# A change to a kernel

A Trainium2 kernel in raw Bass. Each change is traced through the code before it is run; then its result is given, and at the end why.

## The inputs

From the reference program:

~~~python
kernel_name = 'mk_conv_seq_d2_conv_nchw256_r2_a0c261'
~~~

The reference program's inputs, by name, type and shape:

~~~text
x: float32 [8, 128, 64, 64]
L0_conv_sa_wq: float32 [128, 128]
L0_conv_sa_wk: float32 [128, 128]
L0_conv_sa_wv: float32 [128, 128]
L0_conv_sa_wf: float32 [128, 128]
L0_conv_sa_bf: float32 [128]
L0_conv_ca_wq: float32 [128, 128]
L0_conv_ca_wk: float32 [128, 128]
L0_conv_ca_wv: float32 [128, 128]
L0_conv_ca_wf: float32 [128, 128]
L0_conv_ca_bf: float32 [128]
L0_conv_ln_self_g: float32 [128]
L0_conv_ln_self_b: float32 [128]
L0_conv_ln_cross_g: float32 [128]
L0_conv_ln_cross_b: float32 [128]
L0_conv_ffn_w1: float32 [128, 512]
L0_conv_ffn_b1: float32 [512]
L0_conv_ffn_w2: float32 [512, 128]
L0_conv_ffn_b2: float32 [128]
L0_conv_ln_out_g: float32 [128]
L0_conv_ln_out_b: float32 [128]
L1_conv_weight: float32 [128, 128, 3, 3]
L1_conv_gamma: float32 [128]
L1_conv_beta: float32 [128]
~~~

## The kernel

This version passes the check below. Parts that the changes do not touch are left out, as marked.

~~~python
from contextlib import ExitStack
from collections import namedtuple
import concourse.bass as bass
from concourse import mybir
ALU = mybir.AluOpType
ACT = mybir.ActivationFunctionType
AX = mybir.AxisListType
F32 = mybir.dt.float32
F16 = mybir.dt.float16
BF16 = mybir.dt.bfloat16
IMAGES, C, H, W = 8, 128, 64, 64
WIN = 8
TOK = WIN * WIN
HEADS = 8
DH = C // HEADS
STRIPS = H // WIN
SW = WIN * W
PAIRS = SW // (2 * TOK)
# ... lines 19 to 24 left out
DF = 512
FB = DF // C
# ... lines 27 to 33 left out
PER = STRIPS // 2
Unit = namedtuple("Unit", "kind half par no pairs body crosses image i")
def attention_conv(nc, x, wq, wk, wv, wf, bias_rows, gains, shifts, b1, w1, w2, convw, bn, consts, out):
    with ExitStack() as ctx:
        def sb(name, shape, dt=F32):
            return ctx.enter_context(nc.sbuf_tensor(name, shape, dt))
        def bank(name):
            return ctx.enter_context(nc.psum_tensor(name, [128, 512], F32))
        def sem(name):
            return ctx.enter_context(nc.semaphore(name))
        self_out = nc.dram_tensor("self_out", (IMAGES * STRIPS, C, SW), F32, kind="Internal").ap()
        ffn_out = nc.dram_tensor("ffn_out", (IMAGES, C, H * W), F32, kind="Internal").ap()
        wq_sb, wk_sb, wv_sb, wf_sb = (sb(n, [128, 2, C]) for n in ("wq_sb", "wk_sb", "wv_sb", "wf_sb"))
        w1_sb = sb("w1_sb", [128, DF])
        w2_sb = sb("w2_sb", [128, FB, C])
# ... lines 49 to 53 left out
        ident = sb("ident", [128, 128])
# ... lines 55 to 57 left out
        ones2 = sb("ones2", [2, 128], F16)
        brow_f = sb("brow_f", [1, 3 * C])
        brow_hi = sb("brow_hi", [1, 3 * C], F16)
        brow_lo = sb("brow_lo", [1, 3 * C], F16)
        brow = sb("brow", [2, 3, PAIRS, C], F16)
        half_neg = sb("half_neg", [128, PAIRS])
        eps = sb("eps", [128, PAIRS])
        xself = sb("xself", [128, 2, SW])
        xcross = sb("xcross", [128, 2, SW])
        xpatch = sb("xpatch", [128, 2, SW])
# ... lines 68 to 74 left out
        vb = sb("vb", [128, 2, PAIRS * 4, VC])
        negmax = sb("negmax", [128, 2, 8], BF16)
        negmax_b = sb("negmax_b", [128, 2, 8, TOK], BF16)
        prob = sb("prob", [128, 2, 512])
        rden = sb("rden", [128, 2, 4, 2])
        onorm = sb("onorm", [128, 2, PAIRS, C])
        oT = sb("oT", [128, SW])
        stats = sb("stats", [128, PAIRS, 6])
        mv = sb("mv", [128, PAIRS, 2])
# ... lines 84 to 89 stand in the diff
        low_out = sb("low_out", [128, LT])
        kvpad = sb("kvpad", [128, KP, KP])
        xf = sb("xf", [128, SW])
        hid = sb("hid", [128, FB, SW])
        x2 = sb("x2", [128, 2, SW])
        smap = sb("smap", [128, MAP, MAP], BF16)
        yconv = sb("yconv", [128, IMAGES * H * W], F16)
        ystats = sb("ystats", [128, IMAGES * STRIPS, 6])
# ... lines 98 to 106 stand in the diff
        s_xcross = [sem("s_xcross0"), sem("s_xcross1")]
        s_self_stored = [sem("s_self_stored0"), sem("s_self_stored1")]
        s_x2_stored = [sem("s_x2_stored0"), sem("s_x2_stored1")]
# ... lines 110 to 115 left out
        s_rstd = sem("s_rstd")
        s_rstd2 = sem("s_rstd2")
# ... lines 118 to 121 left out
        s_qhi = sem("s_qhi")
        s_qm_hi = sem("s_qm_hi")
        s_qm_lo = sem("s_qm_lo")
# ... lines 125 to 130 stand in the diff
        s_var = sem("s_var")
        s_aggr = sem("s_aggr")
        s_gather = sem("s_gather")
        s_xn = sem("s_xn")
        s_xt = sem("s_xt")
        s_xt_out = sem("s_xt_out")
        s_max = sem("s_max")
        s_neg = sem("s_neg")
        s_negb = sem("s_negb")
        s_s = sem("s_s")
        s_prob = sem("s_prob")
        s_pv = sem("s_pv")
        s_rden = sem("s_rden")
        s_on = sem("s_on")
        s_hid = sem("s_hid")
        s_relu = sem("s_relu")
        s_y2 = sem("s_y2")
        s_stats2 = sem("s_stats2")
        s_mv2 = sem("s_mv2")
        s_var2 = sem("s_var2")
        s_xn2 = sem("s_xn2")
        s_xt2 = sem("s_xt2")
        s_x2 = sem("s_x2")
        s_sign = sem("s_sign")
# ... lines 155 to 168 left out
        def pair_at(units, n):
            for u in units:
                if u is None or n < u.pairs:
                    return None if u is None else (u, n)
                n -= u.pairs
        def head(do, u, low):
            if low is not None and u.kind == "cross":
                do("apply", low)
                do("spread", low)
                do("pad_low", low)
                low = None
            do("gather", u)
# ... lines 181 to 210 stand in the diff
                    if unit_of is not None:
                        for stage in tables[unit_of.kind][distance].get(k, ((), (), ()))[place]:
                            if stage != "conv":
                                do(stage, unit_of)
                            elif not narrow and not (type(unit_of.i) is int and unit_of.i + unit_of.half == 0):
                                do("conv", unit_of, unit_of.i * 2 + (unit_of.half - 1))
                            elif narrow and unit_of.half == 1:
                                do("conv", unit_of, unit_of.i)
            for k in range(u.pairs):
                nxt = pair_at((u, after), k + 1)
                over = pair_at((u, after), k + 2)
                ends(k, 0)
                if nxt:
                    do("scores", *nxt)
                if over:
                    do("rough", *over)
# ... lines 227 to 237 stand in the diff
            def body(i):
                units = units_at(i)
                earlier = units_at(i - 1)[-2:] if not (type(i) is int and i == 0) else [None, None]
                later = units_at(i + 1)[0] if not (type(i) is int and i == PER - 1) else None
# ... lines 242 to 246 left out
            with fori(0, PER - 2) as i:
                body(i + 1)
            body(PER - 1)
            return units_at(PER - 1)[-2:]
        def finish(do, older, last, low):
            if last.kind == "self":
                for stage in ("turn", "project", "apply", "spread", "pool"):
                    do(stage, last)
# ... lines 255 to 268 stand in the diff
                return
# ... lines 270 to 283 stand in the diff
            do("scores", low, 0)
            do("rough", low, 1)
            end()
            do("scores", low, 1)
            end()
            do("weigh", low, 0)
            end()
            do("weigh", low, 1)
            if last.kind == "cross":
# ... lines 293 to 298 stand in the diff
            if last.kind == "cross":
                do("conv", last, STRIPS - 1)
        def walk(fori, do):
            per_image = 2 * STRIPS + 1
            older, last = strips_of_image(do, fori, None, lambda i: [
                unit("self", h, h, i * 2 + h, i, 0, 0, i) for h in range(2)])
            low = unit("low", 0, 0, STRIPS, 0, 0, 0, 0)
            finish(do, older, last, low)
            with fori(0, IMAGES - 1) as n:
                def pairs_of_units(i):
                    no = n * per_image + (i * 4 + (STRIPS + 1))
                    bc = n * PER + i
                    return [unit("self" if u % 2 == 0 else "cross", u // 2, u % 2, no + u,
                                 bc + PER if u % 2 == 0 else bc, bc * 2 + u // 2, n, i) for u in range(4)]
                low = unit("low", 0, 0, n * per_image + STRIPS, n, n * STRIPS, n, 0)
                older, last = strips_of_image(do, fori, low, pairs_of_units)
                finish(do, older, last, unit("low", 0, 0, n * per_image + (3 * STRIPS + 1), n + 1,
                                             n * STRIPS + STRIPS, n, 0))
            low = unit("low", 0, 0, (IMAGES - 1) * per_image + STRIPS, IMAGES - 1, (IMAGES - 1) * STRIPS,
                       IMAGES - 1, 0)
            older, last = strips_of_image(do, fori, low, lambda i: [
                unit("cross", h, h, i * 2 + (h + STRIPS + 1 + (IMAGES - 1) * per_image), i + (IMAGES - 1) * PER,
                     (i + (IMAGES - 1) * PER) * 2 + h, IMAGES - 1, i) for h in range(2)])
            finish(do, older, last, None)
        def convolved(u):
            if type(u.image) is int:
                return u.image * STRIPS + (2 * PER - 2 if type(u.i) is int and u.i * 2 + u.half == STRIPS - 1 else u.i)
            if type(u.i) is int and u.i == 0:
                return u.image * STRIPS
            return u.image * STRIPS + (u.i * 2 + (u.half - 1))
        def telling(stages):
            return lambda stage, *what: stages[stage](*what) if stage in stages else None
        def loads_after(u):
            if u.kind == "low" or (type(u.no) is int and u.no < 2):
                return None
            narrow = type(u.image) is int
            if type(u.i) is int and u.i == 0:
                return u.no - (1 if narrow else 2)
            return u.no - (1 if narrow else 3)
        def step(u):
            return PAIRS // u.pairs
        def pair_no(u, k):
            return u.no * PAIRS + k * step(u)
        def query_source(u):
            return xlow[:, :] if u.kind == "low" else (xself if u.kind == "self" else xcross)[:, u.half, :]
        def key_source(u):
            return xpatch[:, u.half, :] if u.kind == "cross" else query_source(u)
        def which(u):
            return 1 if u.kind == "cross" else 0
        block = ctx.enter_context(nc.Block())
        setup_loads = []
        for m in range(2):
            setup_loads += [(wq_sb[:, m, :], wq[m]), (wk_sb[:, m, :], wk[m]), (wv_sb[:, m, :], wv[m])]
            setup_loads += [(wf_sb[64 * h2:64 * h2 + 64, m, :], wf[m][h2]) for h2 in range(2)]
        setup_loads += [
            (w1_sb[:, :], w1), (w2_sb[:, :, :], w2.rearrange("(b f) n -> f b n", b=FB)), (b1_sb[:, :], b1),
            (gain[:, :], gains), (shift[:, :], shifts), (bn_sb[:, :], bn), (ident[:, :], consts[:, 0:128]),
            (headmask[:, :], consts[:, 128:132]), (half_neg[:, :], consts[:, 132:136]),
            (eps[:, :], consts[:, 264:268]),
            (ones2_f[:, :], consts[0:2, 136:264]), (brow_f[:, :], bias_rows),
            (hid[:, 0:3, :].rearrange("p a b -> p (a b)")[:, 0:TAPS * C], convw)]
        @block.sync
        def _(sp):
            for to, src in setup_loads:
                sp.dma_start(to, src).then_inc(s_setup, 16)
            sp.wait_ge(s_prep_v, 2)
            for r in range(PAIRS):
                for part, src in ((0, brow_hi), (1, brow_lo)):
                    sp.dma_start(brow[part:part + 1, :, r, :],
                                 src[:, :].rearrange("p (a c) -> p a c", a=3)).then_inc(s_brow, 16)
# ... lines 369 to 375 stand in the diff
                if u.kind == "cross":
                    sp.wait_ge(s_self_stored[u.half], u.body * 16 + 16)
                    sp.dma_start(xcross[:, u.half, :], self_out[strip, :, :].rearrange("a c t -> (a c) t")
                                 ).then_inc(s_xcross[u.half], 16)
            walk(nc.sync.Fori, telling({"queries": load_tokens}))
            for h in range(2):
                sp.wait_ge(s_x2_stored[h], 16 * IMAGES * PER)
            def chunk(dram, image, q):
                return dram[bass.ds(image, 1), :, q * CHUNK:(q + 1) * CHUNK].rearrange("a c t -> (a c) t")
            def load(image, q):
                sp.wait_ge(s_last_out[q], image * 16)
                sp.dma_start(lastx[:, q, :], chunk(ffn_out, image, q)).then_inc(s_last_in[q], 16)
            def store(image, q):
                sp.wait_ge(s_sum, image * CHUNKS + q + 1)
                sp.dma_start(chunk(out, image, q), lastx[:, q, :]).then_inc(s_last_out[q], 16)
            for q in range(CHUNKS):
                load(0, q)
            with nc.sync.Fori(0, IMAGES - 1) as i:
# ... lines 394 to 400 left out
            for q in range(CHUNKS):
                sp.wait_ge(s_last_out[q], 16 * IMAGES)
        @block.tensor
        def _(pe):
            mm = nc.tensor.matmul
            def project(u, kind):
                w = (wq_sb if kind == "q" else wk_sb)[:, which(u), :]
                src = (query_source(u) if kind == "q" else key_source(u)).rearrange(
# ... lines 409 to 414 left out
                last.then_inc(s_q if kind == "q" else s_k, 1)
            def project_q(u):
                if u.kind == "self":
                    pe.wait_ge(s_xself_in[u.half], u.body * 16 + 16)
                elif u.kind == "cross":
# ... lines 420 to 422 left out
                pe.wait_ge(s_proj_free, u.no * 3)
                project(u, "q")
            def project_k(u):
                if u.kind == "cross":
                    pe.wait_ge(s_xpatch, u.body * 2 + (u.half + 1))
                pe.wait_ge(s_proj_free, u.no * 3 + 1)
                project(u, "k")
            def project_v(u):
                pe.wait_ge(s_proj_free, u.no * 3 + 2)
                src = key_source(u)
                for p in range(u.pairs):
                    last = mm(ps_proj[:, C * p:C * p + C], src[:, C * p:C * p + C], wv_sb[:, which(u), :],
                              start=True, stop=True, skip_group_check=True)
                last.then_inc(s_v, 1)
            def rough_scores(u, k):
                if k == 0:
                    pe.wait_ge(s_qm_hi, u.no + 1)
                    pe.wait_ge(s_khi, u.no + 1)
                for j in range(4):
                    a = (j // 2) * u.pairs + k
                    last = mm(ps_max[:, 128 * j:128 * j + 128],
                              qm_hi[:, u.par, a, 2 * (j % 2):2 * (j % 2) + 2, :].rearrange("p h t -> p (h t)"),
                              ks_hi[:, u.par, a, :, :].rearrange("p w t -> p (w t)"),
# ... lines 446 to 452 stand in the diff
                for g in range(2):
                    a = g * u.pairs + k
                    for n, (kk, qq) in enumerate(((ks_hi, qm_hi), (ks_hi, qm_lo), (ks_lo, qm_hi))):
                        mm(ps[:, 256 * g:256 * g + 256], kk[:, u.par, a, :, :].rearrange("p w t -> p (w t)"),
                           qq[:, u.par, a, :, :].rearrange("p h t -> p (h t)"),
                           start=(g == 0 and n == 0), stop=False, skip_group_check=True)
                pe.wait_ge(s_negb, pair_no(u, k) + step(u))
                for j in range(4):
                    last = mm(ps[:, 128 * j:128 * j + 128],
                              negmax_b[:, k % 2, 2 * j:2 * j + 2, :].rearrange("p w t -> p (w t)"),
                              identb[:, :], start=False, stop=True, skip_group_check=True)
                last.then_inc(s_s, step(u))
            def weigh(u, k):
                if k == 0:
                    pe.wait_ge(s_proj_free, u.no * 3 + 3)
                pe.wait_ge(s_prob, pair_no(u, k) + step(u))
                pe.wait_ge(s_on, pair_no(u, k))
                for j in range(4):
                    last = mm(ps_o[:, VC * j:VC * j + VC], prob[:, k % 2, 128 * j:128 * j + 128],
                              vb[:, u.par, 4 * k + j, :], start=True, stop=True, skip_group_check=True)
                last.then_inc(s_pv, step(u))
# ... lines 474 to 506 stand in the diff
                    pe.wait_ge(s_yconv, convolved(u))
                pe.wait_ge(s_relu, u.crosses * FB + b)
                if b < FB:
# ... lines 510 to 525 stand in the diff
                pe.wait_ge(s_yconv, u.image * STRIPS + strip)
                for t in range(TAPS):
                    dy, dx = t // 3, t % 3
                    last = mm(ps_hid[:, :].rearrange("p (r w) -> p r w", r=WIN), convs[:, t, :],
                              smap[:, bass.ds(strip * WIN + dy, WIN), dx:dx + W],
                              start=(t == 0), stop=(t == TAPS - 1), skip_group_check=True)
                last.then_inc(s_conv, 1)
            pe.wait_ge(s_setup, 16 * len(setup_loads))
            pe.wait_ge(s_brow, 16 * 2 * PAIRS)
            pe.wait_ge(s_prep_v, 3)
            pe.wait_ge(s_prep_a, 1)
# ... lines 537 to 543 stand in the diff
                "out": turn_out, "conv": conv}))
        @block.scalar
        def _(act):
            activation = nc.scalar.activation
            def take_q(u):
# ... lines 549 to 554 stand in the diff
                                      qc_hi[:, 0:a * TOK].rearrange("p (a t) -> p a t", a=a), ACT.Identity,
                                      scale=headmask[:, h:h + 1])
                last.then_inc(s_qm_hi, 1)
            def take_k(u):
                act.wait_ge(s_k, u.no + 1)
                a = 2 * u.pairs
                for win in range(2):
                    r = slice(64 * win, 64 * win + 64)
                    last = activation(ks_hi[r, u.par, 0:a, win, :],
                                      ps_proj[r, 0:a * TOK].rearrange("p (a t) -> p a t", a=a), ACT.Identity)
                last.then_inc(s_khi, 1)
            def take_v(u):
                act.wait_ge(s_v, u.no + 1)
                a = 4 * u.pairs
                for win in range(2):
                    r = slice(64 * win, 64 * win + 64)
                    last = activation(vb[r, u.par, 0:a, 32 * win:32 * win + 32],
                                      ps_proj[r, 0:a * 32].rearrange("p (a t) -> p a t", a=a), ACT.Identity)
# ... lines 573 to 579 stand in the diff
                src = ps_t[:, 0:n].rearrange("p (a h t) -> p a h t", h=2, t=TOK)
                to = oT[:, 0:n].rearrange("p (a w t) -> p a w t", w=2, t=TOK)
                for win in range(2):
                    for h2 in range(2):
                        last = activation(to[64 * h2:64 * h2 + 64, :, win, :], src[64 * win:64 * win + 64, :, h2, :],
                                          ACT.Identity)
                last.then_inc(s_oT, 1)
            def take_output(u):
                act.wait_ge(s_xt, u.no + 1)
                if u.kind == "self":
                    act.wait_ge(s_self_stored[u.half], u.body * 16)
                    act.wait_ge(s_colsum, u.body * 2 + u.half)
                    to = xa[:, u.half, :]
                elif u.kind == "cross":
                    to = xf[:, :]
                else:
                    act.wait_ge(s_kv0, u.body)
                    to = low_out[:, :]
                m = which(u)
                activation(to, ps_t[:, 0:u.pairs * C], ACT.Identity, bias=shift[:, m:m + 1],
                           scale=gain[:, m:m + 1]).then_inc(s_xt_out, 1)
            def store_self(u):
                act.wait_ge(s_xt_out, u.no + 1)
                act.dma_start(self_out[bass.ds(u.body * 2 + u.half, 1), :, :].rearrange("a c t -> (a c) t"),
                              xa[:, u.half, :]).then_inc(s_self_stored[u.half], 16)
            def take_hidden(u, b):
                act.wait_ge(s_hid, u.crosses * FB + b + 1)
                activation(hid[:, b, :], ps_hid[:, :], ACT.Relu, bias=b1_sb[:, b:b + 1]).then_inc(s_relu, 1)
            def take_out(u):
                act.wait_ge(s_xt2, u.crosses + 1)
                act.wait_ge(s_x2_stored[u.half], u.body * 16)
                src = ps_t[:, :].rearrange("p (v r w) -> p v r w", v=WIN, r=WIN)
                activation(x2[:, u.half, :].rearrange("p (r v w) -> p v r w", r=WIN, v=WIN), src, ACT.Identity,
                           bias=shift[:, 2:3], scale=gain[:, 2:3]).then_inc(s_x2, 1)
                act.wait_ge(s_conv, u.image * STRIPS)
                rows = smap[:, bass.ds(u.i * 2 * WIN + (u.half * WIN + 1), WIN), 1:1 + W]
                activation(rows.rearrange("p r (v w) -> p v r w", v=WIN), src, ACT.Sign,
                           bias=shift[:, 2:3], scale=gain[:, 2:3]).then_inc(s_sign, 1)
                act.wait_ge(s_x2, u.crosses + 1)
                act.dma_start(ffn_out[bass.ds(u.image, 1), :, bass.ds(u.i * 2 * SW + u.half * SW, SW)
                                      ].rearrange("a c t -> (a c) t"),
                              x2[:, u.half, :]).then_inc(s_x2_stored[u.half], 16)
            def take_conv(u, strip):
                act.wait_ge(s_conv, u.image * STRIPS + (strip + 1))
                activation(yconv[:, bass.ds(u.image * H * W + strip * SW, SW)], ps_hid[:, :], ACT.Identity
                           ).then_inc(s_yconv, 1)
            act.wait_ge(s_setup, 16 * len(setup_loads))
            activation(convs[:, :, :].rearrange("p a b -> p (a b)"),
                       hid[:, 0:3, :].rearrange("p a b -> p (a b)")[:, 0:TAPS * C], ACT.Sign).then_inc(s_prep_a, 1)
            act.wait_ge(s_prep_v, 3)
# ... lines 630 to 636 stand in the diff
                "conv": take_conv}))
            act.wait_ge(s_bnab, 3)
            with nc.scalar.Fori(0, IMAGES) as i:
                for q in range(CHUNKS):
                    act.wait_ge(s_sum, i * CHUNKS + (q - 1) if q else i * CHUNKS)
                    activation(lasty[:, q % 2, :], yconv[:, bass.ds(i * H * W + q * CHUNK, CHUNK)], ACT.Identity,
                               bias=bnv[:, 6:7], scale=bnv[:, 4:5]).then_inc(s_affine, 1)
        @block.vector
        def _(dve):
            v = nc.vector
            def split_q(u):
                dve.wait_ge(s_qhi, u.no + 1)
                a = 2 * u.pairs
# ... lines 650 to 655 stand in the diff
                                           qc_lo[:, 0:a * TOK].rearrange("p (a t) -> p a t", a=a),
                                           headmask[:, h:h + 1], None, ALU.mult)
                last.then_inc(s_qm_lo, 1)
            def split_k(u):
                dve.wait_ge(s_khi, u.no + 1)
                a = 2 * u.pairs
                for win in range(2):
                    r = slice(64 * win, 64 * win + 64)
                    last = v.tensor_tensor(ks_lo[r, u.par, 0:a, win, :],
                                           ps_proj[r, 0:a * TOK].rearrange("p (a t) -> p a t", a=a),
                                           ks_hi[r, u.par, 0:a, win, :], ALU.subtract)
                last.then_inc(s_proj_free, 1)
            def maxima(u, k):
                dve.wait_ge(s_max, pair_no(u, k) + step(u))
                v.tensor_reduce(negmax[:, k % 2, :], ps_max[:, :].rearrange("p (a t) -> p a t", t=TOK), AX.X,
                                ALU.max, negate=True).then_inc(s_neg, step(u))
                dve.wait_ge(s_neg, pair_no(u, k) + step(u))
                v.tensor_copy(negmax_b[:, k % 2, :, :],
                              negmax[:, k % 2, :].unsqueeze(2).to_broadcast([128, 8, TOK])
                              ).then_inc(s_negb, step(u))
            def normalise(u, k):
                dve.wait_ge(s_pv, pair_no(u, k) + step(u))
                blocks = ps_o[:, 0:4 * VC].rearrange("p (j c) -> p j c", j=4)
                v.reciprocal(rden[:, k % 2, :, :], blocks[:, :, 64:66]).then_inc(s_rden, step(u))
                dve.wait_ge(s_rden, pair_no(u, k) + step(u))
                for h2 in range(2):
                    r = slice(64 * h2, 64 * h2 + 64)
                    last = v.tensor_tensor(
                        onorm[r, u.par, k, :].rearrange("p (w j d) -> p j w d", w=2, j=4),
# ... lines 685 to 714 stand in the diff
                dve.wait_ge(s_pooled, strip)
                v.tensor_reduce(colsum[:, :], xa[:, u.half, :].rearrange("p (a f) -> p a f", f=DOWN), AX.X,
                                ALU.add).then_inc(s_colsum, 1)
                dve.wait_ge(s_colsum, strip + 1)
                v.tensor_reduce(low_sum[:, bass.ds(u.i * 2 + u.half, 1), :].rearrange("p a (w c) -> p (a w) c", c=2),
                                colsum[:, :].rearrange("p (w r c) -> p w c r", r=DOWN, c=2), AX.X,
                                ALU.add).then_inc(s_pooled, 1)
            def make_low(low):
                dve.wait_ge(s_pooled, low.body * STRIPS + STRIPS)
                q = LH // WIN
                for wi in range(q):
                    last = v.tensor_scalar(
                        xlow[:, :].rearrange("p (a b s t) -> p a b s t", a=q, b=q, s=4)[:, wi, :, :, :],
                        low_sum[:, 4 * wi:4 * wi + 4, :].rearrange("p s (b t) -> p b s t", b=q),
                        1.0 / (DOWN * DOWN), None, ALU.mult)
                last.then_inc(s_xlow, 1)
            def pad_low(low):
                dve.wait_ge(s_xt_out, low.no + 1)
                dve.wait_ge(s_xpatch, low.body * STRIPS)
                q = LH // WIN
                for wi in range(q):
                    for wj in range(q):
                        src = low_out[:, :].rearrange("p (a s v r c) -> p a s v r c", a=q * q, s=4, v=4, r=2)
                        for r in range(2):
                            rows = kvpad[:, WIN * wi:WIN * wi + WIN, WIN * wj:WIN * wj + WIN]
                            last = v.tensor_copy(
                                rows.rearrange("p (s r) (v c) -> p s r v c", r=2, c=2)[:, :, r, :, :],
                                src[:, q * wi + wj, :, :, r, :])
# ... lines 743 to 747 left out
            def conv_stats(u, strip):
                dve.wait_ge(s_yconv, u.image * STRIPS + (strip + 1))
                v.bn_stats(ystats[:, bass.ds(u.image * STRIPS + strip, 1), :].rearrange("p a b -> p (a b)"),
                           yconv[:, bass.ds(u.image * H * W + strip * SW, SW)]).then_inc(s_ystats, 1)
# ... lines 752 to 754 left out
            v.tensor_tensor(brow_lo[:, :], brow_f[:, :], brow_hi[:, :], ALU.subtract).then_inc(s_prep_v, 1)
            v.tensor_copy(ones2[:, :], ones2_f[:, :])
            v.tensor_copy(identb[:, :], ident[:, :])
            v.memset(ks_hi[:, :, :, :, :], 0.0)
            v.memset(ks_lo[:, :, :, :, :], 0.0).then_inc(s_prep_v, 1)
# ... lines 760 to 767 stand in the diff
            dve.wait_ge(s_bnr, 2)
            v.tensor_tensor(bnv[:, 4:5], bnv[:, 3:4], bn_sb[:, 0:1], ALU.mult).then_inc(s_bnab, 1)
            dve.wait_ge(s_bnab, 1)
            v.tensor_tensor(bnv[:, 5:6], bnv[:, 0:1], bnv[:, 4:5], ALU.mult).then_inc(s_bnab, 1)
            dve.wait_ge(s_bnab, 2)
            v.tensor_tensor(bnv[:, 6:7], bn_sb[:, 1:2], bnv[:, 5:6], ALU.subtract).then_inc(s_bnab, 1)
            with nc.vector.Fori(0, IMAGES) as i:
                for q in range(CHUNKS):
                    dve.wait_ge(s_last_in[q], i * 16 + 16)
                    dve.wait_ge(s_affine, i * CHUNKS + q + 1)
                    v.tensor_tensor(lastx[:, q, :], lastx[:, q, :], lasty[:, q % 2, :], ALU.add).then_inc(s_sum, 1)
# ... lines 779 to 799 stand in the diff
                    last = g.tensor_copy(
                        xpatch[:, u.half, TOK * win:TOK * win + TOK].rearrange("p (r c) -> p r c", r=WIN),
# ... lines 802 to 805 left out
            g.memset(vb[:, :, :, :], 0.0).then_inc(s_prep_g, 1)
            pool.wait_ge(s_prep_g, 1)
# ... lines 808 to 814 stand in the diff
            g.tensor_tensor(bnv[:, 3:4], bnv[:, 2:3], half_neg[:, 0:1], ALU.pow).then_inc(s_bnr, 1)
def kernel(**inputs):
# ... lines 817 to 821 left out
    both = lambda name: np.stack([L0["sa_" + name], L0["ca_" + name]])
# ... lines 823 to 830 left out
    arrays = {
        "x": a["x"].reshape(IMAGES, C, STRIPS, WIN, W // WIN, WIN).transpose(0, 2, 1, 4, 3, 5
                                                                             ).reshape(IMAGES * STRIPS, C, SW),
        "wq": both("wq"), "wk": both("wk"), "wv": both("wv"),
        "wf": both("wf").reshape(2, HEADS // 2, 2, DH, C).transpose(0, 2, 1, 3, 4).reshape(2, 2, C // 2, C),
        "bias_rows": np.stack([L0["sa_bf"], L0["ca_bf"], L0["ffn_b2"]]).reshape(1, 3 * C),
        "gains": np.stack([L0["ln_self_g"], L0["ln_cross_g"], L0["ln_out_g"]], axis=1),
        "shifts": np.stack([L0["ln_self_b"], L0["ln_cross_b"], L0["ln_out_b"]], axis=1),
        "b1": L0["ffn_b1"].reshape(FB, C).T,
        "w1": L0["ffn_w1"], "w2": L0["ffn_w2"],
        "convw": a["L1_conv_weight"].transpose(1, 2, 3, 0).reshape(C, TAPS * C),
# ... lines 842 to 854 left out
~~~

## The check

Each version is built for the chip and then run in the instruction-level simulator with its race detector on. The run must end, and the outputs must be finite and agree with the reference within bounds. A version can fail by a data race, a semaphore race, a deadlock, NaN or inf, wrong values, a read of memory that it has not written, or a refusal by the build. The simulator fills memory that was never written with NaN and refuses most reads of bytes that still belong to an earlier tile. The race detector takes semaphore waits and drains, with what follows from them, as order. Queue order serves between TensorE's matmuls and transposes, except in the row-tile case below; on another engine it does not order a compute instruction's write after an earlier compute instruction's read, whatever the distance. It also counts as data races, when nothing orders them, two engines on one PSUM bank and 32-partition quadrant, reads included; two matmuls from different row tiles of one tiling mode into one bank and quadrant; and two Pool instructions in which different Q7 cores both read or both write the same 16 partitions, the cores being counted from each operand's start partition. A wait on an engine's compute instruction covers its earlier compute instructions. Most reads of SBUF or PSUM bytes last written under another tensor's name are refused, padding included.

## Change 1, to the kernel above

~~~diff
--- before.py
+++ after.py
@@ -84,6 +84,11 @@
         vareps = sb("vareps", [128, PAIRS])
         rstd = sb("rstd", [128, PAIRS])
         xn = sb("xn", [128, SW])
+        stats2 = sb("stats2", [128, PAIRS, 6])
+        mv2 = sb("mv2", [128, PAIRS, 2])
+        vareps2 = sb("vareps2", [128, PAIRS])
+        rstd2 = sb("rstd2", [128, PAIRS])
+        xn2 = sb("xn2", [128, SW])
         xa = sb("xa", [128, 2, SW])
         colsum = sb("colsum", [128, SW // DOWN])
         low_sum = sb("low_sum", [128, STRIPS, 32])
@@ -98,9 +103,8 @@
         bnv = sb("bnv", [128, 8])
         lastx = sb("lastx", [128, CHUNKS, CHUNK])
         lasty = sb("lasty", [128, 2, CHUNK])
-        ps_proj, ps_hid, ps_max, ps_o, ps_t, ps_y = (
-            bank(n) for n in ("ps_proj", "ps_hid", "ps_max", "ps_o", "ps_t", "ps_y"))
-        ps_s = [bank("ps_s0"), bank("ps_s1")]
+        ps_proj, ps_hid, ps_max, ps_s, ps_o, ps_t, ps_y, ps_y2 = (
+            bank(n) for n in ("ps_proj", "ps_hid", "ps_max", "ps_s", "ps_o", "ps_t", "ps_y", "ps_y2"))
         s_setup = sem("s_setup")
         s_brow = sem("s_brow")
         s_xself_in = [sem("s_xself_in0"), sem("s_xself_in1")]
@@ -125,6 +129,7 @@
         s_khi = sem("s_khi")
         s_ot = sem("s_ot")
         s_oT = sem("s_oT")
+        s_resid = sem("s_resid")
         s_y = sem("s_y")
         s_stats = sem("s_stats")
         s_mv = sem("s_mv")
@@ -181,30 +186,36 @@
             do("queries", u)
             if low is not None:
                 do("apply", low)
+            do("masks_hi", u)
             do("keys", u)
             if low is not None:
                 do("spread", low)
+            do("masks_lo", u)
             do("values", u)
+            do("take_values", u)
             if low is not None:
                 do("pad_low", low)
             do("rough", u, 0)
             do("scores", u, 0)
             do("rough", u, 1)
         ends_mixed = {
+            "cross": ({0: ((), ("turn", "residual"), ("project",)), 1: (("apply",), (), ("spread",)),
+                       2: ((), ("hidden0",), ("hidden1",)), 3: ((), ("hidden2",), ("hidden3",))},
+                      {0: ((), ("hidden4",), ()), 1: (("apply2",), (), ("out",)), 3: ((), ("conv",), ())}),
+            "self": ({2: ((), ("turn", "residual"), ("project",)), 3: (("apply",), (), ("spread",))},
+                     {0: ((), (), ("pool",))})}
+        ends_narrow = {
             "cross": ({0: ((), ("turn",), ("project",)), 1: (("apply",), (), ("spread",)),
                        2: ((), ("hidden0",), ("hidden1",)), 3: ((), ("hidden2",), ("hidden3",))},
-                      {0: ((), ("hidden4",), ()), 1: (("apply2",), (), ("out",)), 3: ((), ("conv",), ())}),
-            "self": ({2: ((), ("turn",), ("project",)), 3: (("apply",), (), ("spread",))},
-                     {0: ((), (), ("pool",))})}
-        ends_narrow = {
-            "cross": ({0: ((), ("turn",), ("project",)), 1: (("apply",), (), ("spread",)), 2: ((), ("hidden0",), ()),
-                       3: ((), ("hidden1", "hidden2"), ("hidden3", "hidden4"))},
-                      {0: (("apply2",), ("out",), ()), 1: ((), ("conv",), ())}),
+                      {0: ((), ("hidden4",), ()), 1: (("apply2",), ("out",), ()), 2: ((), ("conv",), ())}),
             "self": ({0: ((), ("turn",), ("project",)), 1: (("apply",), (), ("spread",)), 2: ((), ("pool",), ())},
                      {})}
+        starts_mixed = {0: (("queries",), ("masks_hi",)), 1: (("keys",), ("masks_lo",)),
+                        2: (("values",), ("take_values",))}
+        starts_narrow = {0: ((), ("queries", "masks_hi")), 1: (("keys",), ("masks_lo",)),
+                         2: (("values",), ("take_values",))}
         def run_unit(do, u, older, before, after, narrow):
-            starts = {1: ("queries", "keys"), 2: ("values",)} if narrow else {
-                0: ("queries",), 1: ("keys",), 2: ("values",)}
+            starts = starts_narrow if narrow else starts_mixed
             tables = ends_narrow if narrow else ends_mixed
             def ends(k, place):
                 for unit_of, distance in ((older, 1), (before, 0)):
@@ -227,11 +238,16 @@
                 if after and k == 0:
                     do("gather", after)
                 if after:
-                    for stage in starts.get(k, ()):
+                    for stage in starts.get(k, ((), ()))[0]:
                         do(stage, after)
                 ends(k, 1)
                 do("weigh", u, k)
                 ends(k, 2)
+                if after:
+                    for stage in starts.get(k, ((), ()))[1]:
+                        do(stage, after)
+                if narrow and k == u.pairs - 1:
+                    do("residual", u)
         def unit(kind, half, par, no, body, crosses, image, i):
             return Unit(kind, half, par, no, LPAIRS if kind == "low" else PAIRS, body, crosses, image, i)
         def strips_of_image(do, fori, low, units_at):
@@ -255,14 +271,21 @@
                 ends = []
             elif low is not None:
                 do("pool", older)
-                ends = ["turn", "project", "apply", "spread", "hidden0", "hidden1", "hidden2", "hidden3", "hidden4"]
+                do("turn", last)
+                ends = ["project", "apply", "spread", "hidden0", "hidden1", "hidden2", "hidden3", "hidden4"]
+                do("residual", last)
             else:
-                for stage in ("apply2", "out"):
-                    do(stage, older)
-                for strip, stage in enumerate(("turn", "project", "apply"), PER - 1):
-                    do(stage, last)
-                    do("conv", older, strip)
-                for stage in ("spread", "hidden0", "hidden1", "hidden2", "hidden3", "hidden4", "apply2", "out"):
+                do("turn", last)
+                do("hidden4", older)
+                do("project", last)
+                do("apply2", older)
+                do("conv", older, PER - 1)
+                do("out", older)
+                do("apply", last)
+                do("conv", older, PER)
+                do("spread", last)
+                do("conv", older, PER + 1)
+                for stage in ("hidden0", "hidden1", "hidden2", "hidden3", "hidden4", "apply2", "out"):
                     do(stage, last)
                 for strip in range(2 * PER - 2, STRIPS):
                     do("conv", last, strip)
@@ -270,14 +293,16 @@
             def end():
                 if ends:
                     do(ends.pop(0), last)
-            end()
             do("make_low", low)
             do("queries", low)
+            do("masks_hi", low)
             end()
             end()
             do("keys", low)
+            do("masks_lo", low)
             end()
             do("values", low)
+            do("take_values", low)
             end()
             do("rough", low, 0)
             end()
@@ -293,6 +318,7 @@
                 do("apply2", last)
                 do("out", last)
             do("turn", low)
+            do("residual", low)
             if last.kind == "cross":
                 do("conv", last, STRIPS - 2)
             do("project", low)
@@ -369,7 +395,7 @@
             def load_tokens(u):
                 strip = bass.ds(u.body * 2 + u.half, 1)
                 if loads_after(u) is not None:
-                    sp.wait_ge(s_y, loads_after(u))
+                    sp.wait_ge(s_resid, loads_after(u))
                 if u.kind == "self":
                     sp.dma_start(xself[:, u.half, :], x[strip, :, :].rearrange("a c t -> (a c) t")
                                  ).then_inc(s_xself_in[u.half], 16)
@@ -446,7 +472,8 @@
                               start=True, stop=True, skip_group_check=True)
                 last.then_inc(s_max, step(u))
             def scores(u, k):
-                ps = ps_s[k % 2]
+                ps = ps_s
+                pe.wait_ge(s_prob, pair_no(u, k))
                 if k == 0:
                     pe.wait_ge(s_qm_lo, u.no + 1)
                     pe.wait_ge(s_proj_free, u.no * 3 + 2)
@@ -474,33 +501,36 @@
             def turn_heads(u):
                 pe.wait_ge(s_on, u.no * PAIRS + PAIRS)
                 pe.wait_ge(s_xt_out, u.no)
-                pe.wait_ge(s_sign, u.crosses)
+                pe.wait_ge(s_sign, u.crosses - 1 if u.kind == "cross" and type(u.image) is int else u.crosses)
                 for p in range(u.pairs):
                     last = mm(ps_t[:, C * p:C * p + C], onorm[:, u.par, p, :], ident[:, :], is_transpose=True,
                               start=True, stop=True, skip_group_check=True)
                 last.then_inc(s_ot, 1)
-                residual(u, query_source(u), which(u))
-            def residual(u, src, bias):
-                for p in range(u.pairs):
-                    mm(ps_y[:, C * p:C * p + C], src[:, C * p:C * p + C], ident[:, :], is_transpose=True,
+            def residual(ps, pairs, src, bias):
+                for p in range(pairs):
+                    mm(ps[:, C * p:C * p + C], src[:, C * p:C * p + C], ident[:, :], is_transpose=True,
                        start=(p == 0), stop=False, skip_group_check=True)
-                mm(ps_y[:, 0:C * u.pairs], ones2[:, :],
-                   brow[:, bias, 0:u.pairs, :].rearrange("p a c -> p (a c)"), start=False, stop=False,
-                   skip_group_check=True)
+                return mm(ps[:, 0:C * pairs], ones2[:, :],
+                          brow[:, bias, 0:pairs, :].rearrange("p a c -> p (a c)"), start=False, stop=False,
+                          skip_group_check=True)
+            def attention_residual(u):
+                pe.wait_ge(s_xn, pair_no(u, 0))
+                residual(ps_y, u.pairs, query_source(u), which(u)).then_inc(s_resid, 1)
             def project_out(u):
                 pe.wait_ge(s_oT, u.no + 1)
                 for p in range(u.pairs):
                     last = mm(ps_y[:, C * p:C * p + C], oT[:, C * p:C * p + C], wf_sb[:, which(u), :],
                               start=False, stop=True, skip_group_check=True)
                 last.then_inc(s_y, 1)
-            def turn_tokens(pairs, done):
+            def turn_tokens(src, pairs, normalised, count_at, done):
                 for p in range(pairs):
-                    last = mm(ps_t[:, C * p:C * p + C], xn[:, C * p:C * p + C], ident[:, :], is_transpose=True,
+                    pe.wait_ge(normalised, count_at(p))
+                    last = mm(ps_t[:, C * p:C * p + C], src[:, C * p:C * p + C], ident[:, :], is_transpose=True,
                               start=True, stop=True, skip_group_check=True)
                 last.then_inc(done, 1)
             def spread(u):
-                pe.wait_ge(s_xn, u.no + 1)
-                turn_tokens(u.pairs, s_xt)
+                pe.wait_ge(s_sign, u.crosses)
+                turn_tokens(xn, u.pairs, s_xn, lambda p: pair_no(u, p) + step(u), s_xt)
             def hidden(u, b):
                 if b == 0:
                     pe.wait_ge(s_xt_out, u.no + 1)
@@ -510,16 +540,16 @@
                     mm(ps_hid[:, :], w1_sb[:, C * b:C * b + C], xf[:, :], start=True, stop=True,
                        skip_group_check=True).then_inc(s_hid, 1)
                 if b == 0:
-                    residual(u, xf, 2)
+                    pe.wait_ge(s_xn2, u.crosses * PAIRS)
+                    residual(ps_y2, PAIRS, xf, 2)
                 else:
                     for p in range(PAIRS):
-                        last = mm(ps_y[:, C * p:C * p + C], hid[:, b - 1, C * p:C * p + C], w2_sb[:, b - 1, :],
+                        last = mm(ps_y2[:, C * p:C * p + C], hid[:, b - 1, C * p:C * p + C], w2_sb[:, b - 1, :],
                                   start=False, stop=(b == FB), skip_group_check=True)
                 if b == FB:
                     last.then_inc(s_y2, 1)
             def turn_out(u):
-                pe.wait_ge(s_xn2, u.crosses + 1)
-                turn_tokens(PAIRS, s_xt2)
+                turn_tokens(xn2, PAIRS, s_xn2, lambda p: u.crosses * PAIRS + p + 1, s_xt2)
             def conv(u, strip):
                 pe.wait_ge(s_sign, u.image * STRIPS + (strip + (1 if type(strip) is int and strip == STRIPS - 1 else 2)))
                 pe.wait_ge(s_relu, u.crosses * FB + FB)
@@ -537,7 +567,8 @@
             pe.wait_ge(s_prep_g, 2)
             walk(nc.tensor.Fori, telling({
                 "queries": project_q, "keys": project_k, "values": project_v, "rough": rough_scores,
-                "scores": scores, "weigh": weigh, "turn": turn_heads, "project": project_out, "spread": spread,
+                "scores": scores, "weigh": weigh, "turn": turn_heads, "residual": attention_residual,
+                "project": project_out, "spread": spread,
                 "hidden0": lambda u: hidden(u, 0), "hidden1": lambda u: hidden(u, 1),
                 "hidden2": lambda u: hidden(u, 2), "hidden3": lambda u: hidden(u, 3),
                 "hidden4": lambda u: hidden(u, 4),
@@ -549,6 +580,8 @@
                 act.wait_ge(s_q, u.no + 1)
                 a = 2 * u.pairs
                 activation(qc_hi[:, 0:a * TOK], ps_proj[:, 0:a * TOK], ACT.Identity, scale=QS).then_inc(s_qhi, 1)
+            def mask_q_hi(u):
+                a = 2 * u.pairs
                 act.wait_ge(s_qhi, u.no + 1)
                 for h in range(4):
                     last = activation(qm_hi[:, u.par, 0:a, h, :],
@@ -573,7 +606,7 @@
                 last.then_inc(s_proj_free, 1)
             def exponentials(u, k):
                 act.wait_ge(s_s, pair_no(u, k) + step(u))
-                activation(prob[:, k % 2, :], ps_s[k % 2][:, :], ACT.Exp).then_inc(s_prob, step(u))
+                activation(prob[:, k % 2, :], ps_s[:, :], ACT.Exp).then_inc(s_prob, step(u))
             def take_turned(u):
                 act.wait_ge(s_ot, u.no + 1)
                 n = u.pairs * C
@@ -630,7 +663,7 @@
             act.wait_ge(s_prep_g, 2)
             act.wait_ge(s_prep_a, 1)
             walk(nc.scalar.Fori, telling({
-                "queries": take_q, "keys": take_k, "values": take_v, "scores": exponentials, "turn": take_turned,
+                "queries": take_q, "masks_hi": mask_q_hi, "keys": take_k, "take_values": take_v, "scores": exponentials, "turn": take_turned,
                 "spread": take_output, "hidden0": lambda u: take_hidden(u, 0),
                 "hidden1": lambda u: take_hidden(u, 1), "hidden2": lambda u: take_hidden(u, 2),
                 "hidden3": lambda u: take_hidden(u, 3), "pool": store_self, "out": take_out,
@@ -650,6 +683,8 @@
                 v.scalar_tensor_tensor(out=qc_lo[:, 0:a * TOK], in0=ps_proj[:, 0:a * TOK], scalar=QS,
                                        in1=qc_hi[:, 0:a * TOK], op0=ALU.mult, op1=ALU.subtract
                                        ).then_inc(s_proj_free, 1)
+            def mask_q_lo(u):
+                a = 2 * u.pairs
                 dve.wait_ge(s_proj_free, u.no * 3 + 1)
                 for h in range(4):
                     last = v.tensor_scalar(qm_lo[:, u.par, 0:a, h, :],
@@ -685,30 +720,29 @@
                         blocks[r, :, 0:64].rearrange("p j (w h d) -> p j w h d", w=2, h=2)[:, :, :, h2, :],
                         rden[r, k % 2, :, :].unsqueeze(3).to_broadcast([64, 4, 2, DH]), ALU.mult)
                 last.then_inc(s_on, step(u))
-            def norm_stats(pairs, count, done, stats_done, mv_done):
+            def norm_stats(ps, to, mean_var, pairs, done, count, stats_done, mv_done):
                 dve.wait_ge(done, count)
                 for p in range(pairs):
-                    last = v.bn_stats(stats[:, p, :], ps_y[:, C * p:C * p + C])
+                    last = v.bn_stats(to[:, p, :], ps[:, C * p:C * p + C])
                 last.then_inc(stats_done, 1)
                 dve.wait_ge(stats_done, count)
                 dve.sem_inc(s_aggr, 1)
                 for p in range(pairs):
-                    last = v.bn_aggr(mv[:, p, :], stats[:, p, :])
+                    last = v.bn_aggr(mean_var[:, p, :], to[:, p, :])
                 last.then_inc(mv_done, 1)
-            def norm_apply(pairs, count, rstd_done, done):
+            def norm_apply(ps, to, mean_var, factor, pairs, count, rstd_done, done, by):
                 dve.wait_ge(rstd_done, count)
                 for p in range(pairs):
-                    last = v.tensor_scalar(xn[:, C * p:C * p + C], ps_y[:, C * p:C * p + C], mv[:, p, 0:1],
-                                           rstd[:, p:p + 1], ALU.subtract, ALU.mult)
-                last.then_inc(done, 1)
-            def stats1(u):
-                norm_stats(u.pairs, u.no + 1, s_y, s_stats, s_mv)
-            def apply1(u):
-                norm_apply(u.pairs, u.no + 1, s_rstd, s_xn)
-            def stats2(u):
-                norm_stats(PAIRS, u.crosses + 1, s_y2, s_stats2, s_mv2)
-            def apply2(u):
-                norm_apply(PAIRS, u.crosses + 1, s_rstd2, s_xn2)
+                    v.tensor_scalar(to[:, C * p:C * p + C], ps[:, C * p:C * p + C], mean_var[:, p, 0:1],
+                                    factor[:, p:p + 1], ALU.subtract, ALU.mult).then_inc(done, by)
+            def stats_of(u):
+                norm_stats(ps_y, stats, mv, u.pairs, s_y, u.no + 1, s_stats, s_mv)
+            def apply_to(u):
+                norm_apply(ps_y, xn, mv, rstd, u.pairs, u.no + 1, s_rstd, s_xn, step(u))
+            def stats2_of(u):
+                norm_stats(ps_y2, stats2, mv2, PAIRS, s_y2, u.crosses + 1, s_stats2, s_mv2)
+            def apply2_to(u):
+                norm_apply(ps_y2, xn2, mv2, rstd2, PAIRS, u.crosses + 1, s_rstd2, s_xn2, 1)
             def pool(u):
                 strip = u.body * 2 + u.half
                 dve.wait_ge(s_xt_out, u.no + 1)
@@ -760,8 +794,8 @@
             dve.wait_ge(s_prep_v, 3)
             dve.wait_ge(s_prep_g, 2)
             walk(nc.vector.Fori, telling({
-                "queries": split_q, "keys": split_k, "rough": maxima, "weigh": normalise, "project": stats1,
-                "apply": apply1, "hidden4": stats2, "apply2": apply2, "pool": pool, "make_low": make_low,
+                "queries": split_q, "masks_lo": mask_q_lo, "keys": split_k, "rough": maxima, "weigh": normalise, "project": stats_of,
+                "apply": apply_to, "hidden4": stats2_of, "apply2": apply2_to, "pool": pool, "make_low": make_low,
                 "pad_low": pad_low, "conv": conv_stats}))
             dve.wait_ge(s_ystats, IMAGES * STRIPS)
             v.bn_aggr(bnv[:, 0:2], ystats[:, :, :].rearrange("p a b -> p (a b)")).then_inc(s_bn, 1)
@@ -779,21 +813,22 @@
         @block.gpsimd
         def _(pool):
             g = nc.gpsimd
-            def inv_sqrt(pairs, count, mv_done, var_done, rstd_done):
+            def inv_sqrt(var, var_eps, to, pairs, count, mv_done, var_done, rstd_done):
                 pool.wait_ge(mv_done, count)
-                g.tensor_tensor(vareps[:, 0:pairs], mv[:, 0:pairs, 1], eps[:, 0:pairs], ALU.add).then_inc(var_done, 1)
+                g.tensor_tensor(var_eps[:, 0:pairs], var[:, 0:pairs, 1], eps[:, 0:pairs], ALU.add
+                                ).then_inc(var_done, 1)
                 pool.wait_ge(var_done, count)
-                g.tensor_tensor(rstd[:, 0:pairs], vareps[:, 0:pairs], half_neg[:, 0:pairs], ALU.pow
+                g.tensor_tensor(to[:, 0:pairs], var_eps[:, 0:pairs], half_neg[:, 0:pairs], ALU.pow
                                 ).then_inc(rstd_done, 1)
-            def rstd1(u):
-                inv_sqrt(u.pairs, u.no + 1, s_mv, s_var, s_rstd)
-            def rstd2(u):
-                inv_sqrt(PAIRS, u.crosses + 1, s_mv2, s_var2, s_rstd2)
+            def rstd_of(u):
+                inv_sqrt(mv, vareps, rstd, u.pairs, u.no + 1, s_mv, s_var, s_rstd)
+            def rstd2_of(u):
+                inv_sqrt(mv2, vareps2, rstd2, PAIRS, u.crosses + 1, s_mv2, s_var2, s_rstd2)
             def gather(u):
                 if u.kind != "cross":
                     return
                 pool.wait_ge(s_kv, u.image + 1)
-                pool.wait_ge(s_y, loads_after(u))
+                pool.wait_ge(s_resid, loads_after(u))
                 pool.sem_inc(s_gather, 1)
                 rows = kvpad[:, bass.ds(u.i * 2 * STRIDE + u.half * STRIDE, WIN), :]
                 for win in range(STRIPS):
@@ -808,7 +843,7 @@
             for win in range(2):
                 last = g.memset(vb[64 * win:64 * win + 64, :, :, 64 + win:65 + win], 1.0)
             last.then_inc(s_prep_g, 1)
-            walk(nc.gpsimd.Fori, telling({"gather": gather, "project": rstd1, "hidden4": rstd2}))
+            walk(nc.gpsimd.Fori, telling({"gather": gather, "project": rstd_of, "hidden4": rstd2_of}))
             pool.wait_ge(s_bn, 1)
             g.tensor_tensor(bnv[:, 2:3], bnv[:, 1:2], eps[:, 0:1], ALU.add).then_inc(s_bnr, 1)
             pool.wait_ge(s_bnr, 1)
~~~

### Trace

1. The diff, hunk by hunk.
- New SBUF tensors `stats2`, `mv2`, `vareps2`, `rstd2`, `xn2` for the second norm.
- PSUM: `ps_s0` and `ps_s1` become one `ps_s`; `ps_y2` is new. Eight banks before and after.
- New semaphore `s_resid`.
- `head`, `ends_*`, `starts_*`, `run_unit`, `finish`: new stages `masks_hi`, `masks_lo`, `take_values`, `residual`; the narrow cross table delays `hidden4`, `apply2`, `out`, `conv` by one slot.
- `load_tokens` and `gather` test `s_resid` in place of `s_y`.
- `scores` gains `pe.wait_ge(s_prob, pair_no(u, k))`.
- `turn_heads`: lower `s_sign` count for narrow cross units; the residual leaves it for `attention_residual`.
- `turn_tokens` tests `s_xn`/`s_xn2` per pair; `spread` tests `s_sign`; `hidden` uses `ps_y2`.
- `mask_q_hi`, `mask_q_lo` split off; the norm and `inv_sqrt` helpers take their buffers as arguments.

2. Constants. SW = 512, PAIRS = 512/128 = 4, PER = 4, FB = 4. The low unit runs `scores` for k = 0, 1, so LPAIRS = 2 and `step` = 2. Every unit adds 4 to `s_prob`, `s_on`, `s_xn`. Units 0 to 7 are narrow self, 8 is low, 9 to 24 are mixed, 25 is low.

3. Single `ps_s`. `exponentials(u, k)` brings `s_prob` to `pair_no + step`, which is the next pair's `pair_no`. `scores(0,1)` needs 1, `scores(1,0)` needs 4, `scores(8,1)` needs 34: each is the previous exp's completion. The Act read is ordered by `s_s`. `prob[:, k % 2]` is rewritten after `s_s` of `scores(k+2)`, which covers the earlier `weigh(k)`.

4. `s_resid` count: one increment per unit, in order? Narrow self: at k = 3 of its own `run_unit`; the first `finish` branch holds no `residual`, and unit 7 already had its. Low 8: after `do("turn", low)`. Mixed: from the tables when the unit is `before`; unit 24 gets it in `finish`, since no table runs for it. Narrow cross: own k = 3. So `s_resid` ≥ n means units 0 to n−1 did their residual.

5. Loads. Unit 2: `loads_after` = 1, residual of unit 0, the last TensorE read of `xself[:, 0]`; its increment covers unit 0's q, k, v matmuls. Residual(0) sits at k = 3 of unit 0 and queries(2) at k = 0 of unit 1, so no cycle forms. Mixed unit 13 needs 10, residual(9), the previous user of half 0, issued in unit 10 at k = 2. Unit 11 (i = 0) needs 9, the residual of low 8. `gather(14)` needs 11: residual(10) follows `project_k`/`project_v` of unit 10, which read `xpatch[:, 0]`.

6. `ps_y` reuse. `attention_residual` tests `s_xn` ≥ 4·no, all of `apply(no−1)`, which follows that unit's `bn_stats` on the same engine. Narrow: apply(u−1) at k = 1, residual(u) at k = 3. Mixed `finish`: apply(23) came at k = 3 of unit 24. Last low (no 127 = 7·17+8): apply(126) is popped before it. `project_out` accumulates with `start=False`; no `start=True` matmul hits `ps_y` between, as `hidden` now uses `ps_y2`. The rewrite of `xn` follows `s_rstd`, `s_mv`, `s_y`, `s_oT`, `s_ot` and `s_xt_out ≥ u.no`, hence `spread(u−1)`.

7. `ps_y2`. `hidden(u,0)` tests `s_xn2` ≥ 4·crosses, all of `apply2` of the previous cross unit. In the narrow table `apply2(older)` stands at k = 1, `hidden0(before)` at k = 2. First writers: `stats2` by `bn_stats` after `s_y2`, `mv2` by `bn_aggr`, `vareps2` and `rstd2` on Pool, `xn2` by `apply2_to`; each read has its semaphore. Pool operands stay in SBUF. The `xn2` rewrite is behind `s_y2`, which comes after `turn_out(older)` in TensorE order.

8. Split masks. Is `qc_hi` overwritten while `mask_q_hi` reads? `take_q(u+1)` needs `s_q`, from `project_q(u+1)`. Mixed: it follows `rough(u,0)`, which tests `s_qm_hi`, and `scores(u,0)`, which tests `s_qm_lo`; both are issued in unit u−1 (k = 2, 3). `take_values` moves after `weigh`; `project_q(u+1)` needs `s_proj_free` ≥ 3(u+1), raised by it one unit earlier. Of `s_proj_free`, `project_k` needs only the increment of `split_q`. No stage depends on a later one here.

9. `ps_t` has four TensorE writers: `turn_heads`, `spread`, `turn_out`, read by `take_turned`, `take_output`, `take_out`. New narrow cross order, B = `before`, O = `older`: k = 0: `hidden4(O)`, `turn(B)`, `project(B)`; k = 1: `apply2(O)`, `apply(B)`, `out(O)`, `spread(B)`.
- `turn(B)` needs `s_sign` ≥ crosses−1: `take_out` of the unit before O, issued a unit earlier. `take_out(O)` comes later, so the lower count fits.
- `out(O)` against `take_turned(B)`: `project(B)` tests `s_oT` before it in the TensorE queue.
- `out(O)` against `take_output(O)`: `hidden(O,0)` tested `s_xt_out`.
- `spread(B)` against `take_out(O)`: `pe.wait_ge(s_sign, u.crosses)` is O's Sign, which covers the Identity read before it.
First unit 128, crosses 56: count 55, already passed, and the mixed `finish` order matters; checked next.

10. Mixed `finish`: `turn(24)`, `residual(24)`, then `project` and `apply` after `queries(low)`, `spread`, `hidden0..4`, `apply2`, `out(24)`, `turn(low)`. `turn(low)` has crosses = 8n+8 and kind "low", so it needs `take_out(24)`. For unit 128, `head` first runs `spread(low)` with `s_sign` ≥ 56, and `turn(128)` needs `s_xt_out` ≥ 128, so 55 is safe. In mixed steady state `out(older)` at k = 1 follows `spread` of that unit via `hidden0`, and the self `turn` at k = 2 has crosses one above the older cross unit's.

11. `ps_hid` and conv in the narrow tail. Units 128+j have crosses 56+j; `conv(older, i)` runs for half 1 at k = 2. During j = 3: `conv(j=1, 0)` needs `s_sign` ≥ 58, `take_out(j=1)` at k = 1, and `s_relu` ≥ 57·4+4, relus of j = 1. `hidden0(j=2)` follows; `convolved` = 56+1, the conv just taken. Convs 0, 1, 2 run at j = 3, 5, 7. `hidden0(j=6)` runs in j = 7 with `convolved` = 56+3. In `finish`, `conv(older, 3)` uses older's crosses 62: `s_relu` ≥ 252, all four relus of j = 6, which ran in j = 7 (`hidden0..3`). `conv 3` needs sign 61, `conv 4` needs 62, `conv 5` needs 63 from `out(older)`, issued before it. `hidden0(last)` needs 56+6. Convs 6, 7 need 64.

12. New banks against two engines: `ps_y2` is read only by VectorE; `ps_s` only by Act. `hidden(u,4)` writes `ps_y2` before `s_y2`, and `hidden4(O)` reads `hid[:, 3]` after `s_relu`; the next `hid[:, 3]` write needs a later `s_hid`. Lines 242 to 246, which pass `older` and `narrow`, are left out.

13. No ordering gap or cycle was found in the printed lines. The riskiest new access is `spread(B)` writing `ps_t` just after `out(O)`, closed by `pe.wait_ge(s_sign, u.crosses)`; next is the single `ps_s`, closed by the `s_prob` test. The version is expected to pass.

Verdict before the run: it passes the check (chance of passing: 66 in 100).

### Result

The version passed the check.

## Why change 1 passed

A near version failed with a data race:

~~~text
PsumBankConflict: PSUM bank conflict (core 0): DVE READ(ps_y) and the earlier PE WRITE(ps_y) both use PSUM bank 6, partitions 0-31, and nothing orders them: the earlier instruction is PE instruction #145 and engine DVE is only synchronized with PE instructions through #142.
Prior Instruction I-659 :  PE Matmult out=[dt.float32@ps_y_set+384:[[512, 128], [1, 128]]] in=[dt.float32@wf_sb_set:[[256, 128], [1, 128]], dt.float32@oT_set+384:[[512, 128], [1, 128]]] start_tensor_calc=False stop_tensor_calc=True tile_size=(128, 128) tile_position=(0, 0)  update:S[s_y]++1
[cut]
~~~

From that version to this one (the hunks that bear on the fault; 2 others are left out):

~~~diff
--- before.py
+++ after.py
@@ -520,6 +520,7 @@
                 pe.wait_ge(s_oT, u.no + 1)
                 for p in range(u.pairs):
-                    mm(ps_y[:, C * p:C * p + C], oT[:, C * p:C * p + C], wf_sb[:, which(u), :],
-                       start=False, stop=True, skip_group_check=True).then_inc(s_y, step(u))
+                    last = mm(ps_y[:, C * p:C * p + C], oT[:, C * p:C * p + C], wf_sb[:, which(u), :],
+                              start=False, stop=True, skip_group_check=True)
+                last.then_inc(s_y, 1)
             def turn_tokens(src, pairs, normalised, count_at, done):
                 for p in range(pairs):
@@ -546,6 +547,6 @@
                         last = mm(ps_y2[:, C * p:C * p + C], hid[:, b - 1, C * p:C * p + C], w2_sb[:, b - 1, :],
                                   start=False, stop=(b == FB), skip_group_check=True)
-                        if b == FB:
-                            last.then_inc(s_y2, 1)
+                if b == FB:
+                    last.then_inc(s_y2, 1)
             def turn_out(u):
                 turn_tokens(xn2, PAIRS, s_xn2, lambda p: u.crosses * PAIRS + p + 1, s_xt2)
@@ -720,7 +721,7 @@
                         rden[r, k % 2, :, :].unsqueeze(3).to_broadcast([64, 4, 2, DH]), ALU.mult)
                 last.then_inc(s_on, step(u))
-            def norm_stats(ps, to, mean_var, pairs, done, count_at, count, stats_done, mv_done):
+            def norm_stats(ps, to, mean_var, pairs, done, count, stats_done, mv_done):
+                dve.wait_ge(done, count)
                 for p in range(pairs):
-                    dve.wait_ge(done, count_at(p))
                     last = v.bn_stats(to[:, p, :], ps[:, C * p:C * p + C])
                 last.then_inc(stats_done, 1)
@@ -736,10 +737,9 @@
                                     factor[:, p:p + 1], ALU.subtract, ALU.mult).then_inc(done, by)
             def stats_of(u):
-                norm_stats(ps_y, stats, mv, u.pairs, s_y, lambda p: pair_no(u, p) + step(u), u.no + 1, s_stats, s_mv)
+                norm_stats(ps_y, stats, mv, u.pairs, s_y, u.no + 1, s_stats, s_mv)
             def apply_to(u):
                 norm_apply(ps_y, xn, mv, rstd, u.pairs, u.no + 1, s_rstd, s_xn, step(u))
             def stats2_of(u):
-                norm_stats(ps_y2, stats2, mv2, PAIRS, s_y2, lambda p: u.crosses * PAIRS + p + 1, u.crosses + 1,
-                           s_stats2, s_mv2)
+                norm_stats(ps_y2, stats2, mv2, PAIRS, s_y2, u.crosses + 1, s_stats2, s_mv2)
             def apply2_to(u):
                 norm_apply(ps_y2, xn2, mv2, rstd2, PAIRS, u.crosses + 1, s_rstd2, s_xn2, 1)
~~~

`ps_y` and `ps_y2` are each one `[128, 512]` F32 bank, and each pair's output takes 128 columns of it on all 128 partitions. The Trainium skill, "PSUM — Partial Sum Buffer", says two engines on one bank and quadrant collide even on disjoint columns; the check counts the same.

The change signals per pair in `norm_apply` and waits per pair in `turn_tokens`. That holds because the handoff is `xn`/`xn2` in SBUF; the banks read stay guarded by full counts, `pe.wait_ge(s_xn, pair_no(u, 0))` and `pe.wait_ge(s_xn2, u.crosses * PAIRS)`.

The PSUM handoff stays whole: `project_out` ends with `last.then_inc(s_y, 1)`, and `norm_stats` has `dve.wait_ge(done, count)` before its loop, so no `bn_stats` starts until all of the unit's `project_out` matmuls (four, or `u.pairs` for the low unit) are complete.

The near version incremented `s_y` on every matmul and waited on `count_at(p)` inside the loop. DVE, likely the `bn_stats` of pair 0, read `ps_y` synchronized through PE #142, while I-659 (#145, offset 384, pair 3) wrote the same bank. The per-pair `s_y2` had the same shape on `ps_y2` (not run to that point); the passing version increments it once, under `if b == FB`. The pass is a simulator result only.

On a chip. No chip run of this version is shown, and a pass in the simulator leaves that open.

The trace in hindsight. The forecast was right. Steps 3, 6, 7 and 9 carried it, closing reuse of `ps_s`, `ps_y`, `ps_y2` and `ps_t`. The whole-bank handoff on `s_y`/`s_y2` was touched only in passing in steps 6, 7 and 12, and step 13 ranked `ps_t` riskiest.

Step 9 is false in "`ps_t` has four TensorE writers": the printed code has three, `turn_heads`, `spread` and `turn_out`, the ones the step lists, so the miscount did not change the verdict. Step 12 holds: the next unit's write of `hid[:, 3]` waits on an `s_hid` increment from a matmul that follows `hidden4` of the older unit in TensorE order.

Steps 2 (`LPAIRS` = 2, inferred from `scores` at k = 0, 1) and 12 (the passing of `older` and `narrow`) rested on left-out lines; the pass shows that those lines cause no fault in the simulator, not what they say.

To carry over. When a change splits one completion signal into per-slice signals, check where the slices live: slices of one PSUM bank on the same partitions cannot be read by VectorE until the last matmul into that bank has completed, unless TensorE waits for the read before its later matmuls into that bank, while SBUF slices can be handed over one by one.
